# A change to a kernel

A Trainium2 kernel in raw Bass. Each change is traced through the code before it is run; then its result is given, and at the end why.

## The inputs

From the reference program:

~~~python
kernel_name = 'mk_flamingo_gated_d1_seqx_r4_f274e8'
~~~

The reference program's inputs, by name, type and shape:

~~~text
x: float32 [4, 512, 256]
ctx_1024: float32 [4, 512, 256]
g_xattn: float32 [1]
g_ffn: float32 [1]
L0_xattn_igate_kernel: float32 [768, 4]
L0_xattn_igate_bias: float32 [4]
L0_xattn_fgate_kernel: float32 [768, 4]
L0_xattn_fgate_bias: float32 [4]
L0_xattn_outnorm_scale: float32 [256]
L0_ffn_gate_w: float32 [9, 256]
L0_ffn_dyn_gate_w: float32 [8, 128, 256]
L0_ffn_dyn_up_w: float32 [8, 128, 256]
L0_ffn_dyn_down_w: float32 [8, 256, 128]
L0_ffn_sh_gate_w: float32 [1, 512, 256]
L0_ffn_sh_up_w: float32 [1, 512, 256]
L0_ffn_sh_down_w: float32 [1, 256, 512]
~~~

## The kernel

This version passes the check below. Parts that the changes do not touch are left out, as marked.

~~~python
import concourse.bass as bass
from concourse import mybir
from contextlib import ExitStack
def gated_mlstm_moe_block(nc, A, out):
    fp32, f32r, bf16, i32 = (mybir.dt.float32, mybir.dt.float32r, mybir.dt.bfloat16, mybir.dt.int32)
    ALU = mybir.AluOpType
    ACT = mybir.ActivationFunctionType
    AX = mybir.AxisListType
    P = 128
    B, SEQ, HD = 4, 512, 256
    NH, DH = 4, 64
    DA = DH + 1
    NC = SEQ // P
    NT = B * NC
    T = B * SEQ
    KH = HD // P
    E, EI = 8, 128
    SI = 512
    IC = SI // P
    CAP = 320
    EJ = 3
    EROWS = [128, 128, 64]
    NV = 5
    AHEAD = 14
    GAP = 2
    SHIFT = 4096.0
    DVE_HOT = (2, 2, 2, 3)
    HS = SEQ // 2
    NG = IC * 2
    HSTATS = (9, 17, 25, 30, 33)
    HNORM = (10, 18, 26, 31, 34)
    ADDX = (11, 19, 27, 32)
    STATS2 = (13, 21, 29, 35)
    NORM2 = (14, 22, 30, 36)
    X2T = (15, 23, 31, 37)
    ROUTE = (17, 25, 33, 38)
    CHOOSE = (18, 26, 34, 39)
    PICK = (19, 27, 35, 40)
    COUNT = (20, 28, 36, 41)
    CAPAC = (21, 29, 37, 42)
    ONEHOT = (22, 30, 38, 43)
    LISTS = (23, 31, 38, 45)
    GATEUP = (18, 26, 34, 42)
    DOWN = (24, 32, 40, 48)
    DSTEP = 2
    LAST = DOWN[B - 1] + DSTEP * NC + 1
    QSCALE = float(DH) ** -0.5
    NEG = -1.0e30
    ctx = ExitStack()
    with ctx:
        def sb(name, shape, dt=fp32):
            return ctx.enter_context(nc.sbuf_tensor(name, shape, dt))
        def sem(name):
            return ctx.enter_context(nc.semaphore(name))
        def bank(name):
            return ctx.enter_context(nc.psum_tensor(name, [P, 512], fp32))
        def order(h):
            return (h % 2) * 2 + h // 2
        def due(t, starts, count=1, every=1):
            return [(b, i) for b in range(B) for i in range(count) if starts[b] + i * every == t]
        def due_half(t, starts):
            return [(b, i) for b, i in due(t, starts, 2) if b < B - 1] + [(B - 1, 0)] * (starts[B - 1] == t)
        head_parts = [(b, 0, NC) for b in range(B - 1)] + [(B - 1, 0, NC // 2), (B - 1, NC // 2, NC)]
        def bc(ap, axis, n):
            ap = ap.unsqueeze(axis)
            shape = list(ap.shape)
            shape[axis] = n
            return ap.to_broadcast(shape)
        xs = sb("xs", [P, NT, HD])
        v_aug = sb("v_aug", [P, NT, NH, DA])
        kT = sb("kT", [P, KH, T])
        qT = sb("qT", [P, KH, T])
        x2T = sb("x2T", [P, KH, T])
        normed = sb("normed", [P, 2, NC, HD])
        wgu_sh = sb("wgu_sh", [P, 2, KH, SI])
        wd_sh = sb("wd_sh", [P, IC, HD])
        wgu_dyn = sb("wgu_dyn", [P, 2, E, KH, EI])
        wd_dyn = sb("wd_dyn", [P, E, HD])
        w_route = sb("w_route", [P, KH, E + 1])
        w_gates = sb("w_gates", [P, 3 * KH, 2 * NH])
        b_rows = sb("b_rows", [P, 2])
        w_rows = sb("w_rows", [P, 2 * KH, 2, 8, NH])
        g_pair = sb("g_pair", [P, 2])
        tanh_g = sb("tanh_g", [P, 2])
        half_gf = sb("half_gf", [P, 1])
        out_scale = sb("out_scale", [P, HD])
        ident = sb("ident", [P, P])
        ident_b = sb("ident_b", [P, P], bf16)
        tri_b = sb("tri_b", [P, P], bf16)
        ones_b = sb("ones_b", [P, P], bf16)
        causal_b = sb("causal_b", [P, NH, P], bf16)
        iota1 = sb("iota1", [P, P], bf16)
        tri_e = sb("tri_e", [P, E, E])
        row_of = sb("row_of", [P, NH, 32])
        head_of = sb("head_of", [P, NH])
        rep_of = sb("rep_of", [P, 8])
        is_a = sb("is_a", [P, 1])
        is_m = sb("is_m", [P, 1])
        is_hi = sb("is_hi", [P, 1])
        is_lo = sb("is_lo", [P, 1])
        hi_less_lo = sb("hi_less_lo", [P, 1])
        m_head = sb("m_head", [P, NH])
        a_head = sb("a_head", [P, NH])
        parity = sb("parity", [P, 2])
        par_sel = sb("par_sel", [P, P])
        pair_row = sb("pair_row", [P, B, 2])
        m_half = sb("m_half", [P, 16])
        act_sh = sb("act_sh", [P, 2, IC, SEQ])
        fmin, fabs, parts, u_row, w_row, n_row, av, av_lo = (act_sh[:, i // IC, i % IC, :] for i in range(2 * IC))
        fexp, av_hi = parts, fabs.bitcast(f32r)
        sig = sb("sig", [P, 2, SEQ])
# ... lines 112 to 161 left out
        before = sb("before", [P, NC, E])
# ... lines 163 to 175 left out
        sdyn = sb("sdyn", [P, NC])
        w_shared = sb("w_shared", [P, NT])
        tile_j = sb("tile_j", [P, NC * E])
        pk = sb("pk", [P, NC * E])
# ... lines 180 to 191 left out
        q_flat = qT[:, :, :].rearrange("p k t -> p (k t)")
        n_e = EJ * HD
        ek = KH * T // n_e
        rows = [(k_flat if e < ek else q_flat)[:, (e % ek) * n_e:(e % ek + 1) * n_e].rearrange("p (j h) -> p j h", j=EJ)
# ... lines 196 to 198 left out
        act_d = n_flat[:, 2 * KH * CAP:2 * (KH + 1) * CAP].rearrange("p (r s) -> p r s", r=2)
        s0_ps, s1_ps, d_ps, h_ps, t_ps, g_ps, u_ps, y_ps = (
            bank(s) for s in ("s0_ps", "s1_ps", "d_ps", "h_ps", "t_ps", "g_ps", "u_ps", "y_ps"))
        qk_ps = [s_[:, 0:2 * P] for s_ in (s0_ps, s1_ps)]
        far_ps = [s_[:, 2 * P:2 * P + 2 * DA] for s_ in (s0_ps, s1_ps)]
        kv_ps = h_ps[:, NH * DA:NH * DA + 2 * DA].rearrange("p (a d) -> p a d", a=2)
        gate_ps = [g_ps, u_ps, y_ps, h_ps]
        qt_ps = [(s0_ps, d_ps), (s1_ps, t_ps)]
        gu_ps = [g_ps, u_ps]
        def x2T_bank(b, k):
            return (s0_ps, s1_ps)[k] if b == B - 1 else t_ps
        def route_bank(b):
            return x2T_bank(b, 0)[:, 0:NC * (E + 1)].rearrange("p (c e) -> p c e", c=NC)
        near_ps = h_ps[:, 0:NH * DA].rearrange("p (h d) -> p h d", h=NH)
        csum_ps = t_ps[:, 64:64 + NC * E].rearrange("p (c e) -> p c e", c=NC)
        slots_ps = t_ps[:, 128:128 + E * EJ * NV]
        x2_dram = nc.dram_tensor("x2_rows", (T, HD), fp32, kind="Internal").ap()
# ... lines 216 to 246 left out
        uv_ready, state_ready, heads_ready = sem("uv_ready"), sem("state_ready"), sem("heads_ready")
        hvar_ready, hrstd_ready, z_ready, x1_ready = (
            sem("hvar_ready"), sem("hrstd_ready"), sem("z_ready"), sem("x1_ready"))
        hscale_ready, scale2_ready = sem("hscale_ready"), sem("scale2_ready")
        var2_ready, rstd2_ready, x2_ready = sem("var2_ready"), sem("rstd2_ready"), sem("x2_ready")
        x2T_psum, x2T_ready = sem("x2T_psum"), sem("x2T_ready")
        route_psum, route_read = sem("route_psum"), sem("route_read")
        lsh_ready, ex_ready = sem("lsh_ready"), sem("ex_ready")
        valid_ready, csum_psum, csum_read = sem("valid_ready"), sem("csum_psum"), sem("csum_read")
        t9_ready, e9_ready = sem("t9_ready"), sem("e9_ready")
        pk_ready, val_ready = sem("pk_ready"), sem("val_ready")
        onehot_ready, onehot_pool, slots_psum, slots_read = sem("onehot_ready"), sem("onehot_pool"), sem("slots_psum"), sem("slots_read")
        gu_psum, sig_ready, act_ready = sem("gu_psum"), sem("sig_ready"), sem("act_ready")
        y_psum, o_ready = sem("y_psum"), sem("o_ready")
        x2_stored = [sem(f"x2_stored{b}") for b in range(B)]
        o_stored = [sem(f"o_stored{b}") for b in range(B)]
        slots_ready = sem("slots_ready")
        gathered = [sem(f"gathered{e}") for e in range(E)]
        xgT_psum, xgT_ready = sem("xgT_psum"), sem("xgT_ready")
        dg_psum, du_psum, dsig_ready, dact_ready = (
            sem("dg_psum"), sem("du_psum"), sem("dsig_ready"), sem("dact_ready"))
        dy_psum, ys_ready = sem("dy_psum"), sem("ys_ready")
        added = sem("added")
        block = ctx.enter_context(nc.Block())
        @block.sync
        def _(sp):
            for b in range(B):
                sp.dma_start(xs[:, b * NC:(b + 1) * NC, :], x_v[b]).then_inc(x_in[b], 16)
                sp.dma_start(kT[:, :, b * SEQ:(b + 1) * SEQ], kT_v[b]).then_inc(k_in[b], 16)
            for b in range(B):
                sp.dma_start(v_aug[:, b * NC:(b + 1) * NC, :, 0:DH].rearrange("p c h d -> p (c h) d"),
                             v_v[b]).then_inc(v_in, 16)
            sp.wait_ge(ones_ready, 2)
            sp.dma_start(out[T:T + P, :], state[:, 0, :, :].rearrange("p i d -> p (i d)")[:, 0:HD]).then_inc(
                spare_zero, 16)
            sp.dma_start(wgu_sh[:, :, :, :], A["wgu_sh"]).then_inc(w_sh_in, 16)
            sp.dma_start(wd_sh[:, :, :], A["wd_sh"]).then_inc(w_sh_in, 16)
            sp.dma_start(wgu_dyn[:, :, :, :, :], A["wgu_dyn"]).then_inc(w_dyn_in, 16)
            sp.dma_start(wd_dyn[:, :, :], A["wd_dyn"]).then_inc(w_dyn_in, 16)
            for t in range(LAST):
                for b, _ in due(t, NORM2):
                    sp.wait_ge(x2_ready, b + 1)
                    sp.dma_start(x2_v[b], normed[:, b % 2, :, :]).then_inc(x2_stored[b], 16)
                for b, _ in due(t - DSTEP * NC, DOWN):
                    sp.wait_ge(o_ready, NC * (b + 1))
                    sp.dma_start(out_v[b], xs[:, b * NC:(b + 1) * NC, :]).then_inc(o_stored[b], 16)
            for b in range(B):
                sp.wait_ge(x2_stored[b], 16)
                sp.wait_ge(o_stored[b], 16)
            sp.wait_ge(added, 16 * E * EJ)
        @block.gpsimd
        def _(pool):
            done = [0]
            def step(ins):
                done[0] += 1
                ins.then_inc(pool_step, 1)
                pool.wait_ge(pool_step, done[0])
            pool.memset(m_half[:, :], -0.5)
            pool.memset(ones_b[:, :], 1.0)
            pool.memset(tri_b[:, :], 1.0)
            pool.memset(causal_b[:, :, :], 0.0)
            pool.memset(tri_e[:, :, :], 1.0)
            pool.memset(row_of[:, :, :], 0.0)
            pool.memset(slots[:, :, :, :], 0.0)
            pool.memset(carry[:, :], 0.0)
            pool.memset(carry_b[:, :], 0.0)
            pool.memset(keep9[:, :, :], 1.0)
            step(pool.memset(ident[:, :], 0.0))
            pool.affine_select(out=ident[:, :], in_=ident[:, :], compare_op=ALU.not_equal, fill=1.0, base=0,
                               pattern=[[-1, P]], channel_multiplier=1)
            step(pool.affine_select(out=row_of[:, :, :], in_=row_of[:, :, :], compare_op=ALU.not_equal, fill=1.0,
                                    base=0, pattern=[[-1, NH], [-4, 32]], channel_multiplier=1))
            pool.tensor_copy(ident_b[:, :], ident[:, :])
            pool.affine_select(out=tri_b[:, :], in_=tri_b[:, :], compare_op=ALU.is_ge, fill=0.0, base=0,
                               pattern=[[1, P]], channel_multiplier=-1)
            pool.affine_select(out=causal_b[:, :, :], in_=causal_b[:, :, :], compare_op=ALU.is_ge, fill=NEG, base=0,
                               pattern=[[0, NH], [1, P]], channel_multiplier=-1)
            pool.affine_select(out=tri_e[:, :, :], in_=tri_e[:, :, :], compare_op=ALU.is_gt, fill=0.0, base=0,
                               pattern=[[1, E], [-1, E]], channel_multiplier=0)
            pool.iota(iota1[:, :], pattern=[[1, P]], base=1, channel_multiplier=0,
                      allow_small_or_imprecise_dtypes=True)
            pool.iota(spare_row[:, :], pattern=[[0, 1]], base=T - int(SHIFT), channel_multiplier=1,
                      allow_small_or_imprecise_dtypes=True)
            pool.iota(val[:, :, 0:1], pattern=[[0, NT * E], [0, 1]], base=-int(SHIFT), channel_multiplier=NT,
                      allow_small_or_imprecise_dtypes=True)
            pool.iota(val[:, :, 1:2].rearrange("p (n e) v -> p n (e v)", e=E), pattern=[[1, NT], [0, E]],
                      base=0, channel_multiplier=0,
                      allow_small_or_imprecise_dtypes=True).then_inc(consts_ready, 1)
            def rsqrt(m, src, dst, ready, count, signal):
                pool.wait_ge(ready, count)
                pool.tensor_tensor(dst[:, 0:m], src[:, 0:m], m_half[:, 0:m], ALU.pow).then_inc(signal, 1)
            def scaled_v(n):
                b, c = divmod(n, NC)
                if n >= 2:
                    pool.wait_ge(near_psum, n - 1)
                pool.tensor_tensor(uv[:, n % 2, :, :], v_aug[:, n, :, :], bc(u_t[:, c, b, :], 2, DA),
                                   ALU.mult).then_inc(uv_ready, 1)
            def add_x(b, i):
                c = slice(i * NC // 2, (i + 1) * NC // 2)
                pool.wait_ge(z_ready, 2 * b + i + 1)
                if b == 0 and i == 0:
                    pool.wait_ge(tanh_ready, 1)
                z = heads[:, b % 2, c, :, 0:DH]
                xb = xs[:, b * NC:(b + 1) * NC, :].rearrange("p c (h d) -> p c h d", h=NH)[:, c, :, :]
                step(pool.tensor_tensor(z, z, bc(out_scale[:, :].rearrange("p (h d) -> p h d", h=NH), 1, NC // 2),
                                        ALU.mult))
                pool.tensor_tensor(xb, z, xb, ALU.add).then_inc(x1_ready, 1)
            def one_hots(b, c):
                pool.wait_ge(pk_ready, b + 1)
                if b >= 1:
                    pool.wait_ge(slots_psum, b)
                for m in range(c * E, (c + 1) * E):
                    last = pool.tensor_scalar(onehot[:, m, :], iota1[:, :], pk[:, m:m + 1], None, ALU.is_equal)
                last.then_inc(onehot_pool, 1)
# ... lines 361 to 366 left out
            scaled_v(0)
            for t in range(LAST):
                if t % 2 == 1 and (t + 1) // 2 < NT:
                    scaled_v((t + 1) // 2)
                for p, (b, c0, c1) in enumerate(head_parts):
                    if HSTATS[p] == t:
                        g = slice(c0 * NH, c1 * NH)
                        rsqrt((c1 - c0) * NH, var_eps[:, g], rstd[:, g], hvar_ready, p + 1, hrstd_ready)
                for u in due_half(t, ADDX):
                    add_x(*u)
                for b, _ in due(t, STATS2):
                    rsqrt(NC, var2, rstd2, var2_ready, b + 1, rstd2_ready)
                for b, _ in due(t, CAPAC):
                    for c in range(DVE_HOT[b], NC):
                        one_hots(b, c)
            def gather(first, last):
                for i in range(first, min(last, E * EJ)):
                    e, j = divmod(i, EJ)
                    pool.indirect_dma_start(
                        out=rows[e][0:EROWS[j], j, :], out_offset=None, in_=x2_dram[:, :],
                        in_offset=bass.IndirectOffsetOnAxis(ap=slot_g[0:EROWS[j], i:i + 1], axis=0),
                        bounds_check=T - 1, oob_is_err=False).then_inc(gathered[e], 16)
            def scatter_add(e):
                if e == 0:
                    pool.wait_ge(slots_ready, 2)
                pool.wait_ge(ys_ready, e + 1)
                if e >= 1:
                    pool.wait_ge(added, 16 * EJ * e)
                for j in range(EJ):
                    pool.indirect_dma_start(
                        out=out[:, :], out_offset=bass.IndirectOffsetOnAxis(
                            ap=slot_s[0:EROWS[j], e * EJ + j:e * EJ + j + 1], axis=0),
                        in_=rows[e][0:EROWS[j], j, :], in_offset=None,
                        bounds_check=T + P - 1, oob_is_err=True, compute_op=ALU.add).then_inc(added, 16)
# ... lines 401 to 411 left out
        def _(act):
            done = [0]
            def step(ins):
                done[0] += 1
                ins.then_inc(act_step, 1)
                act.wait_ge(act_step, done[0])
# ... lines 418 to 422 left out
            for i in range(B + 2):
                if i < B:
# ... lines 425 to 427 left out
                    for c in range(NC):
                        n = i * NC + c
                        last = act.activation(normed[:, i % 2, c, :], xs[:, n, :], ACT.Identity,
                                              scale=hscale[:, n:n + 1], bias=hshift[:, n:n + 1])
                    last.then_inc(q_ready, 1)
# ... lines 433 to 459 left out
            for dst, src, c0 in ((u_t, s0_ps, 0), (w_t, d_ps, 1), (n_t, h_ps, 0)):
                act.copy(dst[:, c0:NC, :, :],
                         src[:, :].rearrange("p (c b r) -> p c b r", c=NC, b=B)[:, c0:NC, :, 0:NH])
            act.copy(dec_t[:, :, :, :].rearrange("p b a c -> p (b a c)"), y_ps[:, 0:B * 2 * NC]).then_inc(cols_ready, 1)
            act.wait_ge(small_in, 16 * 5)
            act.activation(tanh_g[:, :], g_pair[:, :], ACT.Tanh).then_inc(tanh_ready, 1)
            def decay(n):
                act.wait_ge(d_psum, n + 1)
                if n >= 2:
                    act.wait_ge(c_ready, n - 1)
                act.activation(dexp[:, n % 2, :], d_ps[:, :], ACT.Exp).then_inc(dexp_ready, 1)
            def norm_heads(b, i):
                hb = heads[:, b % 2, :, :, :].rearrange("p c h d -> p (c h) d")
                act.wait_ge(hscale_ready, b + 1)
                for g in range(i * NC * NH // 2, (i + 1) * NC * NH // 2):
                    last = act.activation(hb[:, g, 0:DH], hb[:, g, 0:DH], ACT.Identity, scale=hscale[:, g:g + 1],
                                          bias=hshift[:, g:g + 1])
                last.then_inc(z_ready, 1)
            def norm_rows(b):
                act.wait_ge(scale2_ready, b + 1)
                if b >= 2:
                    act.wait_ge(x2_stored[b - 2], 16)
                    act.wait_ge(x2T_psum, KH * (b - 1))
                for c in range(NC):
                    last = act.activation(normed[:, b % 2, c, :], xs[:, b * NC + c, :], ACT.Identity,
                                          scale=scale2[:, c:c + 1], bias=shift2[:, c:c + 1])
                last.then_inc(x2_ready, 1)
            def copy_x2T(b, k):
                act.wait_ge(x2T_psum, KH * b + k + 1)
                act.copy(x2T[:, k, b * SEQ:(b + 1) * SEQ], x2T_bank(b, k)[:, :]).then_inc(x2T_ready, 1)
            def copy_route(b):
                act.wait_ge(route_psum, b + 1)
                if b >= 2:
                    act.wait_ge(t9_ready, b - 1)
                act.copy(logit[:, b % 2, :, :], route_bank(b)).then_inc(route_read, 1)
            def gate_sigmoid(b, i):
                m = NG * b + i
                act.wait_ge(gu_psum, m + 1)
                if m >= 2:
                    act.wait_ge(act_ready, m - 1)
                act.activation(sig[:, m % 2, 0:HS], gu_ps[m % 2][:, 0:HS], ACT.Tanh, scale=0.5).then_inc(sig_ready, 1)
            for t in range(LAST):
                if t % 2 == 0 and t // 2 < NT:
                    decay(t // 2)
                for u in due(t - 1, GATEUP, NG):
                    gate_sigmoid(*u)
                for u in due_half(t, HNORM):
                    norm_heads(*u)
                for b, _ in due(t, NORM2):
                    if b < B - 1:
                        norm_rows(b)
                for u in due(t, X2T, KH):
                    copy_x2T(*u)
                for b, _ in due(t, ROUTE):
                    copy_route(b)
                for b, _ in due(t, CHOOSE):
                    act.wait_ge(lsh_ready, b + 1)
                    act.activation(ex[:, :, :], lsh[:, :, :], ACT.Exp).then_inc(ex_ready, 1)
                for b, _ in due(t, CAPAC):
                    act.wait_ge(t9_ready, b + 1)
                    act.activation(e9[:, :, :], t9[:, :, :], ACT.Exp).then_inc(e9_ready, 1)
            def copy_xgT(e):
                act.wait_ge(xgT_psum, e + 1)
                if e >= 2:
                    act.wait_ge(du_psum, e - 1)
                act.copy(xgT[:, e % 2, 0, :], s0_ps[:, 0:CAP])
                act.copy(xgT[:, e % 2, 1, :], d_ps[:, 0:CAP]).then_inc(xgT_ready, 1)
            def weigh(e):
                act.wait_ge(dy_psum, e + 1)
                for j in range(EJ):
                    src = y_ps[:, j * HD:(j + 1) * HD] if j < 2 else t_ps[0:EROWS[2], 0:HD]
                    last = act.activation(rows[e][0:EROWS[j], j, :], src, ACT.Copy,
                                          scale=slot_w[0:EROWS[j], e * EJ + j:e * EJ + j + 1])
                last.then_inc(ys_ready, 1)
            for e in range(E + 1):
                if e < E:
                    copy_xgT(e)
                    act.wait_ge(dg_psum, e + 1)
                    if e >= 2:
                        act.wait_ge(dact_ready, e - 1)
                    act.activation(sig[:, e % 2, 0:CAP], g_ps[:, 0:CAP], ACT.Tanh, scale=0.5).then_inc(dsig_ready, 1)
                if e >= 1:
                    weigh(e - 1)
        @block.tensor
        def _(pe):
            pe.wait_ge(consts_ready, 1)
            def gates_k(b):
                pe.wait_ge(k_in[b], 16)
                for m in range(KH):
                    pe.matmul(gate_ps[b][0:64, :], w_rows[:, KH + m, :, :, :].rearrange("p q j h -> p (q j h)"),
                              kT[:, m, b * SEQ:(b + 1) * SEQ], start=(m == 0), stop=False)
            def gates_q(b):
                pe.wait_ge(qT_act, b + 1)
                pe.wait_ge(qT_dve, b + 1)
                for m in range(KH):
                    last = pe.matmul(gate_ps[b][0:64, :], w_rows[:, m, :, :, :].rearrange("p q j h -> p (q j h)"),
                                     qT[:, m, b * SEQ:(b + 1) * SEQ], start=False, stop=(m == KH - 1))
                last.then_inc(gates_psum, 1)
            for b in range(B):
                pe.wait_ge(q_ready, b + 1)
                if b >= 2:
                    pe.wait_ge(qT_act, b - 1)
                    pe.wait_ge(qT_dve, b - 1)
                for k, dst in enumerate(qt_ps[b % 2]):
                    for c in range(NC):
                        last = pe.transpose(dst[:, c * P:(c + 1) * P], normed[:, b % 2, c, k * P:(k + 1) * P],
# ... lines 566 to 577 left out
            pe.wait_ge(decsel_ready, 1)
            pe.matmul(y_ps[:, 0:B * 2 * NC], par_sel[:, :], dec_sel[:, :, :, :].rearrange("p b a c -> p (b a c)"),
                      start=True, stop=True).then_inc(cols_psum, 1)
            pe.wait_ge(drows_ready, 1)
# ... lines 582 to 585 left out
            def scores(n):
                b, c = divmod(n, NC)
                tok = slice(n * P, (n + 1) * P)
                r = slice(32 * b, 32 * b + 32)
                if n >= 1:
                    pe.wait_ge(dexp_ready, n)
                pe.matmul(d_ps[:, :], dl[r, c * P:(c + 1) * P], dr[r, c, :, :].rearrange("p h s -> p (h s)"),
                          start=True, stop=False)
                pe.matmul(d_ps[:, :], ident_b[:, :], causal_b[:, :, :].rearrange("p h s -> p (h s)"),
                          start=False, stop=True).then_inc(d_psum, 1)
                if n >= 1:
                    pe.wait_ge(far_ready, n)
                for h in range(NH):
                    g = slice(DH * (h % 2), DH * (h % 2) + DH)
                    i = h // 2
                    last = pe.matmul(qk_ps[h % 2][:, i * P:(i + 1) * P], kT[g, i, tok], qT[g, i, tok],
                                     start=True, stop=True)
                if c > 0:
                    pe.wait_ge(state_ready, n)
                    for i in range(2):
                        last = pe.matmul(far_ps[i], qT[:, i, tok], state[:, (n - 1) % 2, i, :], start=True, stop=True)
                last.then_inc(scores_psum, 1)
            def near(n):
                if n >= 0:
                    pe.wait_ge(c_ready, n + 1)
                    pe.wait_ge(state_ready, n + 1)
                if n >= 1:
                    pe.wait_ge(heads_ready, n)
                for h in range(NH if n >= 0 else 0):
                    last = pe.matmul(near_ps[:, h, :], cmat[:, n % 2, order(h) * P:(order(h) + 1) * P],
                                     v_aug[:, n, h, :], start=True, stop=True)
                if n + 1 < NT:
                    pe.wait_ge(uv_ready, n + 2)
                    for h in range(NH):
                        g = slice(DH * (h % 2), DH * (h % 2) + DH)
                        last = pe.matmul(kv_ps[g, h // 2, :], v_aug[:, n + 1, h, 0:DH], uv[:, (n + 1) % 2, h, :],
                                         start=True, stop=True)
                last.then_inc(near_psum, 1)
            def transpose_x2(b, k):
                pe.wait_ge(x2_ready, b + 1)
                if b == B - 1:
                    pe.wait_ge(far_ready, NT)
                elif k >= 1:
                    pe.wait_ge(x2T_ready, KH * b + k)
                elif b >= 1:
                    pe.wait_ge(slots_read, b)
                for c in range(NC):
                    last = pe.transpose(x2T_bank(b, k)[:, c * P:(c + 1) * P], normed[:, b % 2, c, k * P:(k + 1) * P],
                                        ident[:, :])
                last.then_inc(x2T_psum, 1)
            def route(b):
                pe.wait_ge(x2T_ready, KH * (b + 1))
                for c in range(NC):
                    s = slice((b * NC + c) * P, (b * NC + c + 1) * P)
                    for k in range(KH):
                        last = pe.matmul(route_bank(b)[:, c, :], x2T[:, k, s], w_route[:, k, :],
                                         start=(k == 0), stop=(k == KH - 1))
                last.then_inc(route_psum, 1)
            def count(b):
                pe.wait_ge(valid_ready, b + 1)
                pe.wait_ge(route_read, b + 1)
                if b >= 1:
                    pe.wait_ge(slots_read, b)
                pe.matmul(csum_ps, ones_b[:, :], bc(carry_b[:, :], 1, NC), start=True, stop=False)
                for k in range(1, NC):
                    pe.matmul(csum_ps[:, k:NC, :], ones_b[:, :], valid_b[:, 0:NC - k, :], start=False, stop=False)
                pe.matmul(csum_ps, tri_b[:, :], valid_b[:, :, :], start=False, stop=True).then_inc(csum_psum, 1)
            def list_slots(b):
                pe.wait_ge(onehot_ready, sum(DVE_HOT[:b + 1]))
                pe.wait_ge(onehot_pool, NC * (b + 1) - sum(DVE_HOT[:b + 1]))
                pe.wait_ge(val_ready, EJ * (b + 1))
                pe.wait_ge(csum_read, b + 1)
                for e in range(E):
                    for c in range(NC):
                        m = c * E + e
                        last = pe.matmul(slots_ps[:, e * EJ * NV:(e + 1) * EJ * NV], onehot[:, m, :],
                                         val_j[:, m, :, :].rearrange("p j v -> p (j v)"),
                                         start=(c == 0), stop=(c == NC - 1))
                last.then_inc(slots_psum, 1)
            def gate_up(b, i):
                m = NG * b + i
                s = slice(b * SEQ + (i // IC) * HS, b * SEQ + (i // IC + 1) * HS)
                w_i = slice((i % IC) * P, (i % IC + 1) * P)
                pe.wait_ge(x2T_ready, KH * (b + 1))
                if m == 0:
                    pe.wait_ge(w_sh_in, 32)
                if m >= 2:
                    pe.wait_ge(act_ready, m - 1)
                for w in range(2):
                    for k in range(KH):
                        last = pe.matmul(gu_ps[m % 2][:, w * HS:(w + 1) * HS], wgu_sh[:, w, k, w_i],
                                         x2T[:, k, s], start=(k == 0), stop=(k == KH - 1))
                last.then_inc(gu_psum, 1)
            def down(b, c):
                pe.wait_ge(act_ready, NG * b + IC * (c // (NC // 2) + 1))
                if b * NC + c >= 1:
                    pe.wait_ge(o_ready, b * NC + c)
                for i in range(IC):
                    last = pe.matmul(y_ps[:, 0:HD], act_sh[:, b % 2, i, c * P:(c + 1) * P], wd_sh[:, i, :],
                                     start=(i == 0), stop=(i == IC - 1))
                last.then_inc(y_psum, 1)
            for t in range(LAST):
                n = t // 2
                if t % 2 == 0 and n < NT:
                    scores(n)
                if t % 2 == 1 and n <= NT:
                    near(n - 1)
                for u in due(t, GATEUP, NG):
                    gate_up(*u)
                for u in due(t, DOWN, NC, DSTEP):
                    down(*u)
                for b, _ in due(t, COUNT):
                    count(b)
                for b, _ in due(t, LISTS):
                    list_slots(b)
                for u in due(t, X2T, KH):
                    transpose_x2(*u)
                for b, _ in due(t, ROUTE):
                    route(b)
            def spread(e):
                pe.wait_ge(gathered[e], 16 * EJ)
                if e >= 1:
                    pe.wait_ge(xgT_ready, e)
                for k, dst in ((0, s0_ps), (1, d_ps)):
                    for t in range(EJ):
                        m = EROWS[t]
                        last = pe.transpose(dst[:, t * P:t * P + m], rows[e][0:m, t, k * P:(k + 1) * P],
                                            ident[0:m, 0:m])
                last.then_inc(xgT_psum, 1)
            def expert_gate_up(e):
                pe.wait_ge(xgT_ready, e + 1)
                if e >= 1:
                    pe.wait_ge(dact_ready, e)
                for w, dst, signal in ((0, g_ps, dg_psum), (1, u_ps, du_psum)):
                    for k in range(KH):
                        last = pe.matmul(dst[:, 0:CAP], wgu_dyn[:, w, e, k, :], xgT[:, e % 2, k, :],
                                         start=(k == 0), stop=(k == KH - 1))
                    last.then_inc(signal, 1)
            def expert_down(e):
                pe.wait_ge(dact_ready, e + 1)
                if e >= 1:
                    pe.wait_ge(ys_ready, e)
                for t in range(EJ):
                    m = EROWS[t]
                    dst = y_ps[:, t * HD:(t + 1) * HD] if t < 2 else t_ps[0:m, 0:HD]
                    last = pe.matmul(dst, act_d[:, e % 2, t * P:t * P + m], wd_dyn[:, e, :], start=True, stop=True)
                last.then_inc(dy_psum, 1)
            pe.wait_ge(w_dyn_in, 32)
            pe.wait_ge(o_ready, NT)
            pe.wait_ge(slots_read, B)
            spread(0)
            for e in range(E):
                expert_gate_up(e)
# ... lines 739 to 742 left out
        def _(dve):
            done = [0]
            def step(ins):
                done[0] += 1
                ins.then_inc(dve_step, 1)
                dve.wait_ge(dve_step, done[0])
            def count(ins):
                done[0] += 1
                ins.then_inc(dve_step, 1)
                return done[0]
            stats_done = [0]
            def variance(m, width, eps, mean=mean):
                dve.tensor_tensor(st_s[:, 0:m], st[:, 0:m, 1], st[:, 0:m, 4], ALU.add)
                dve.tensor_tensor(st_v[:, 0:m], st[:, 0:m, 2], st[:, 0:m, 5], ALU.add)
                step(dve.tensor_tensor(st_d[:, 0:m], st[:, 0:m, 1], st[:, 0:m, 4], ALU.subtract))
                dve.tensor_scalar(mean[:, 0:m], st_s[:, 0:m], 0.5, None, ALU.mult)
                dve.tensor_scalar(st_v[:, 0:m], st_v[:, 0:m], 1.0 / width, eps, ALU.mult, ALU.add)
                step(dve.scalar_tensor_tensor(out=st_d2[:, 0:m], in0=st_d[:, 0:m], scalar=0.25, in1=st_d[:, 0:m],
                                              op0=ALU.mult, op1=ALU.mult))
# ... lines 762 to 765 left out
            def gate_weights():
                dve.wait_ge(small_in, 16 * 5)
                for m in range(KH):
                    for q in range(2):
                        wq, wk, wv = (bc(w_gates[:, m + KH * i, q * NH:(q + 1) * NH], 1, 8) for i in range(3))
                        dve.tensor_copy(w_rows[:, m, q, :, :], wq)
                        last = dve.tensor_tensor(w_rows[:, KH + m, q, :, :], wk, wv, ALU.add)
                last.then_inc(gate_w_ready, 1)
# ... lines 774 to 791 left out
            for i in range(B + 2):
                if i < B:
                    dve.wait_ge(x_in[i], 16)
                    for c in range(NC):
                        last = dve.bn_stats(st[:, c, :], xs[:, i * NC + c, :])
                    step(last)
                    cols = slice(i * NC, (i + 1) * NC)
                    variance(NC, HD, 1e-5, mean[:, cols])
                    dve.tensor_tensor(var_eps[:, cols], st_v[:, 0:NC], st_d2[:, 0:NC], ALU.add).then_inc(var1_ready, 1)
                if 1 <= i <= B:
# ... lines 802 to 822 left out
            step(dve.scalar_tensor_tensor(out=a_row[:, :], in0=gi_row[:, :], scalar=b_rows[:, 0:1], in1=cs[:, :],
                                          op0=ALU.add, op1=ALU.subtract))
            step(dve.tensor_tensor_scan(m_row[:, :], ones_row[:, :], a_row[:, :], -3.0e38, ALU.mult, ALU.max))
            dve.tensor_tensor(dec_row[:, 1:NC], m_row[:, P - 1:(NC - 1) * P:P], m_row[:, 2 * P - 1:NC * P:P],
                              ALU.subtract)
# ... lines 828 to 849 left out
            def decay_scores(n):
                b, c = divmod(n, NC)
                dve.wait_ge(scores_psum, n + 1)
                dve.wait_ge(dexp_ready, n + 1)
# ... lines 854 to 868 left out
            def new_state(n):
                b, c = divmod(n, NC)
                dve.wait_ge(near_psum, n + 1)
                if n == 0:
                    dve.wait_ge(spare_zero, 16)
                if n >= 2:
                    dve.wait_ge(scores_psum, n)
                if c == 0 or c == NC - 1:
                    for a in range(2):
                        g, d = slice(DH * a, DH * a + DH), slice(DA * a, DA * a + DA)
                        last = dve.tensor_copy(state[g, n % 2, :, d], kv_ps[g, :, :])
                    last.then_inc(state_ready, 1)
                else:
                    dve.wait_ge(state_ready, n)
                    for i in range(2):
                        for a in range(2):
                            g, d = slice(DH * a, DH * a + DH), slice(DA * a, DA * a + DA)
                            last = dve.scalar_tensor_tensor(
                                out=state[g, n % 2, i, d], in0=state[g, (n - 1) % 2, i, d],
                                scalar=dec_t[g, b, i, c:c + 1], in1=kv_ps[g, i, :], op0=ALU.mult, op1=ALU.add)
                    last.then_inc(state_ready, 1)
            def join(n):
                b, c = divmod(n, NC)
                dve.wait_ge(near_psum, n + 2)
                dve.wait_ge(far_ready, n + 1)
                if b >= 2 and c == 0:
                    dve.wait_ge(x1_ready, 2 * (b - 1))
                dve.scalar_tensor_tensor(
                    out=heads[:, b % 2, c, :, :].rearrange("p h d -> p (h d)"),
                    in0=far[:, n % 2, :, :].rearrange("p h d -> p (h d)"), scalar=QSCALE,
                    in1=h_ps[:, 0:NH * DA], op0=ALU.mult, op1=ALU.add).then_inc(heads_ready, 1)
                dve.wait_ge(heads_ready, n + 1)
                for h in range(NH):
                    last = dve.bn_stats(st_h[:, c * NH + h, :], heads[:, b % 2, c, h, 0:DH])
                stats_done[0] = count(last)
            def head_stats(p, b, c0, c1):
# ... lines 905 to 907 left out
                a_sum = count(dve.scalar_tensor_tensor(out=den[:, g], in0=hb[:, :, DH], scalar=-1.0, in1=hb[:, :, DH],
                                                       op0=ALU.mult, op1=ALU.max))
                dve.wait_ge(dve_step, stats_done[0])
                sums = count(dve.tensor_tensor(st_s[:, g], st_h[:, g, 1], st_h[:, g, 4], ALU.add))
                dve.wait_ge(dve_step, a_sum)
                a_max = count(dve.tensor_tensor(den[:, g].rearrange(ch, h=NH), den[:, g].rearrange(ch, h=NH),
                                                n_t[:, c0:c1, b, :], ALU.max))
                difs = count(dve.tensor_tensor(st_d[:, g], st_h[:, g, 1], st_h[:, g, 4], ALU.subtract))
                m2 = count(dve.tensor_tensor(st_v[:, g], st_h[:, g, 2], st_h[:, g, 5], ALU.add))
# ... lines 917 to 931 left out
            def head_norm(p, b, c0, c1):
# ... lines 933 to 939 left out
                if p < B:
                    shift.then_inc(hscale_ready, 1)
                    return
                step(shift)
                hb = heads[:, b % 2, :, :, :].rearrange("p c h d -> p (c h) d")
# ... lines 945 to 948 left out
                z = heads[:, b % 2, c0:c1, :, 0:DH]
                xb = xs[:, b * NC + c0:b * NC + c1, :].rearrange("p c (h d) -> p c h d", h=NH)
                step(dve.tensor_tensor(z, z, bc(out_scale[:, :].rearrange("p (h d) -> p h d", h=NH), 1, c1 - c0),
                                       ALU.mult))
                dve.tensor_tensor(xb, z, xb, ALU.add).then_inc(x1_ready, 1)
            def norm2_stats(b):
                dve.wait_ge(x1_ready, 2 * (b + 1))
                for c in range(NC):
                    last = dve.bn_stats(st[:, c, :], xs[:, b * NC + c, :])
                step(last)
                variance(NC, HD, 1e-5, mean2)
                dve.tensor_tensor(var2[:, :], st_v[:, 0:NC], st_d2[:, 0:NC], ALU.add).then_inc(var2_ready, 1)
            def norm2(b):
                dve.wait_ge(rstd2_ready, b + 1)
                if b == B - 1:
                    dve.wait_ge(x2_stored[b - 2], 16)
                    dve.wait_ge(x2T_psum, KH * (b - 1))
                    for c in range(NC):
                        last = dve.tensor_scalar(normed[:, b % 2, c, :], xs[:, b * NC + c, :], mean2[:, c:c + 1],
                                                 rstd2[:, c:c + 1], ALU.subtract, ALU.mult)
                    last.then_inc(x2_ready, 1)
                    return
                if b >= 1:
                    dve.wait_ge(x2_ready, b)
# ... lines 973 to 975 left out
            def choose(b):
                lg = logit[:, b % 2, :, 0:E]
                pq = "p (c i) j -> p c i j"
                dve.wait_ge(route_read, b + 1)
                maxed = count(dve.tensor_reduce(lmax[:, :], lg, AX.X, ALU.max))
                absed = count(dve.scalar_tensor_tensor(out=labs[:, :, :], in0=lg, scalar=-1.0, in1=lg, op0=ALU.mult,
                                                       op1=ALU.max))
                li, lj = bc(lg, 3, E), bc(lg, 2, E)
                pd4, pm4 = (t[:, :, :].rearrange(pq, c=NC) for t in (pd, pm))
# ... lines 985 to 987 left out
                dve.wait_ge(dve_step, absed)
                amax = count(dve.tensor_tensor(pm4, bc(labs[:, :, :], 2, E), bc(labs[:, :, :], 3, E), ALU.max))
                flat = "p m j -> p (m j)"
                tri = bc(tri_e[:, :, :].rearrange("p i j -> p (i j)"), 1, NC)
# ... lines 992 to 1008 left out
            def pick(b):
# ... lines 1010 to 1024 left out
                dve.wait_ge(dve_step, dens)
                dens = count(dve.tensor_scalar(mden[:, :, :], mden[:, :, :], 1e-30, None, ALU.max))
                dve.wait_ge(dve_step, less)
                chosen = count(dve.scalar_tensor_tensor(out=valid[:, :, :].rearrange(ce),
# ... lines 1029 to 1047 left out
            def capacity(b):
# ... lines 1049 to 1071 left out
                dve.wait_ge(dve_step, masked)
                step(dve.tensor_reduce(lmax[:, :], l9[:, :, :], AX.X, ALU.max))
                dve.tensor_tensor(t9[:, :, :], l9[:, :, :], bc(lmax[:, :], 2, E + 1), ALU.subtract).then_inc(t9_ready, 1)
            def weights(b):
# ... lines 1076 to 1079 left out
                routed = count(dve.tensor_reduce(sdyn[:, :], e9[:, :, 0:E], AX.X, ALU.add))
                dve.wait_ge(dve_step, inverse)
                scale = count(dve.tensor_scalar(rsum[:, :], rsum[:, :], half_gf[:, :], None, ALU.mult))
                kept = count(dve.tensor_tensor(rw[:, :, :], rw[:, :, :], kf, ALU.mult))
                dve.wait_ge(dve_step, scale)
                step(dve.tensor_tensor(sdyn[:, :], sdyn[:, :], rsum[:, :], ALU.mult))
                step(dve.tensor_tensor(rw[:, :, :], rw[:, :, :], bc(sdyn[:, :], 2, E), ALU.mult))
                rf = rw[:, :, :].rearrange("p c e -> p (c e)")
                vb = val[:, b * NC * E:(b + 1) * NC * E, :]
                if b >= 1:
                    dve.wait_ge(slots_psum, b)
                step(dve.tensor_copy(vb[:, :, 2], rf))
                step(dve.tensor_tensor(res[:, :], rf, vb[:, :, 2], ALU.subtract))
                part = count(dve.tensor_copy(vb[:, :, 3], res[:, :]))
                dve.tensor_tensor(w_shared[:, b * NC:(b + 1) * NC], e9[:, :, E], rsum[:, :], ALU.mult)
                dve.wait_ge(dve_step, part)
                step(dve.tensor_tensor(res[:, :], res[:, :], vb[:, :, 3], ALU.subtract))
                step(dve.tensor_copy(vb[:, :, 4], res[:, :]))
                for j in range(EJ):
                    dve.scalar_tensor_tensor(out=val_j[:, :, j, :], in0=bc(tile_j[:, :], 2, NV), scalar=float(j),
                                             in1=vb, op0=ALU.is_equal,
                                             op1=ALU.mult).then_inc(val_ready, 1)
            def one_hots(b, c):
                m = slice(c * E, (c + 1) * E)
                dve.tensor_tensor(onehot[:, m, :], bc(iota1[:, :], 1, E), bc(pk[:, m], 2, P),
                                  ALU.is_equal).then_inc(onehot_ready, 1)
            def add_slots(b):
                dve.wait_ge(slots_psum, b + 1)
                sf = slots[:, :, :, :].rearrange("p e j v -> p (e j v)")
                dve.tensor_tensor(sf, sf, slots_ps, ALU.add).then_inc(slots_read, 1)
                dve.wait_ge(slots_read, b + 1)
            def silu_mul(b, i):
                m = NG * b + i
                dve.wait_ge(sig_ready, m + 1)
                if b >= 2 and i == 0:
                    dve.wait_ge(y_psum, NC * (b - 1))
                step(dve.scalar_tensor_tensor(out=sig[:, m % 2, 0:HS], in0=sig[:, m % 2, 0:HS], scalar=1.0,
                                              in1=gu_ps[m % 2][:, 0:HS], op0=ALU.add, op1=ALU.mult))
                dve.tensor_tensor(act_sh[:, b % 2, i % IC, (i // IC) * HS:(i // IC + 1) * HS], sig[:, m % 2, 0:HS],
                                  gu_ps[m % 2][:, HS:2 * HS], ALU.mult).then_inc(act_ready, 1)
            def shared_out(b, c):
                n = b * NC + c
                dve.wait_ge(y_psum, n + 1)
                dve.scalar_tensor_tensor(out=xs[:, n, :], in0=y_ps[:, 0:HD], scalar=w_shared[:, n:n + 1],
                                         in1=xs[:, n, :], op0=ALU.mult, op1=ALU.add).then_inc(o_ready, 1)
            for t in range(LAST):
                n = t // 2
                if t % 2 == 0 and n < NT:
                    decay_scores(n)
                if t % 2 == 1 and 1 <= n <= NT:
                    join(n - 1)
                if t % 2 == 1 and n < NT:
                    new_state(n)
                for u in due(t - 1, GATEUP, NG):
                    silu_mul(*u)
                for u in due(t - 1, DOWN, NC, DSTEP):
                    shared_out(*u)
                for p, part in enumerate(head_parts):
                    if HSTATS[p] == t:
                        head_stats(p, *part)
                for p, part in enumerate(head_parts):
                    if HNORM[p] == t:
                        head_norm(p, *part)
                for b, _ in due(t, STATS2):
                    norm2_stats(b)
                for b, _ in due(t, NORM2):
                    norm2(b)
                for b, _ in due(t, CHOOSE):
                    choose(b)
                for b, _ in due(t, PICK):
                    pick(b)
                for b, _ in due(t, CAPAC):
                    capacity(b)
                    weights(b)
                for b, _ in due(t, ONEHOT):
                    for c in range(DVE_HOT[b]):
                        one_hots(b, c)
                for b, _ in due(t, LISTS):
                    add_slots(b)
                if t == LISTS[B - 1]:
                    sl = slots[:, :, :, :].rearrange("p e j v -> p (e j) v")
                    dve.tensor_tensor(slot_w[:, :], sl[:, :, 3], sl[:, :, 4], ALU.add)
                    step(dve.tensor_tensor(slot_id[:, :], sl[:, :, 0], sl[:, :, 1], ALU.add))
                    step(dve.tensor_scalar(slot_id[:, :], slot_id[:, :], SHIFT, None, ALU.add))
                    dve.tensor_scalar(slot_g[:, :], slot_id[:, :], float(T - 1), None, ALU.min).then_inc(slots_ready, 1)
                    step(dve.tensor_scalar(spare[:, :], slot_id[:, :], SHIFT, spare_row[:, :], ALU.is_ge, ALU.mult))
                    dve.tensor_tensor(slot_w[:, :], slot_w[:, :], sl[:, :, 2], ALU.add)
                    dve.tensor_tensor(slot_s[:, :], slot_id[:, :], spare[:, :], ALU.add).then_inc(slots_ready, 1)
            for e in range(E):
                dve.wait_ge(dsig_ready, e + 1)
                step(dve.scalar_tensor_tensor(out=sig[:, e % 2, 0:CAP], in0=sig[:, e % 2, 0:CAP], scalar=1.0,
                                              in1=g_ps[:, 0:CAP], op0=ALU.add, op1=ALU.mult))
                dve.wait_ge(du_psum, e + 1)
                if e >= 2:
                    dve.wait_ge(dy_psum, e - 1)
                dve.tensor_tensor(act_d[:, e % 2, :], sig[:, e % 2, 0:CAP], u_ps[:, 0:CAP],
                                  ALU.mult).then_inc(dact_ready, 1)
def kernel(**inputs):
    import numpy as np
# ... lines 1179 to 1181 left out
    P, KH = 128, 2
    def lay(t):
        return np.ascontiguousarray(t)
    x = a["x"].reshape(16, P, 256).transpose(1, 0, 2)
    ctx = a["ctx_1024"].reshape(16, P, 256).transpose(1, 0, 2)
# ... lines 1187 to 1189 left out
    laid = {
# ... lines 1191 to 1193 left out
        "wgu_sh": lay(sh.reshape(2, 512, KH, P).transpose(3, 0, 2, 1)),
        "wd_sh": lay(a["L0_ffn_sh_down_w"][0].reshape(256, 4, P).transpose(2, 1, 0)),
        "wgu_dyn": lay(dyn.reshape(2, 8, P, KH, P).transpose(4, 0, 1, 3, 2)),
        "wd_dyn": lay(a["L0_ffn_dyn_down_w"].transpose(2, 0, 1)),
        "w_route": lay(a["L0_ffn_gate_w"].reshape(9, KH, P).transpose(2, 1, 0)),
        "w_gates": lay(gates.reshape(3 * KH, P, 8).transpose(1, 0, 2)),
        "b_rows": lay(np.tile(np.stack([a["L0_xattn_igate_bias"], a["L0_xattn_fgate_bias"]], axis=1), (32, 1))),
# ... lines 1201 to 1205 left out
    aps = {k: nc.dram_tensor(f"in_{k}", v.shape, fp32, kind="ExternalInput").ap() for k, v in laid.items()}
    out = nc.dram_tensor("out_rows", (2048 + P, 256), fp32, kind="ExternalOutput").ap()
    gated_mlstm_moe_block(nc, aps, out)
    r = run(nc, [{f"in_{k}": v for k, v in laid.items()}], core_ids=[0])
    return r.results[0]["out_rows"][:2048].reshape(P, 16, 256).transpose(1, 0, 2).reshape(4, 512, 256)
~~~

## The check

Each version is built for the chip and then run in the instruction-level simulator with its race detector on. The run must end, and the outputs must be finite and agree with the reference within bounds. A version can fail by a data race, a semaphore race, a deadlock, NaN or inf, wrong values, a read of memory that it has not written, or a refusal by the build. The simulator fills memory that was never written with NaN and refuses most reads of bytes that still belong to an earlier tile. The race detector takes semaphore waits and drains, with what follows from them, as order. Queue order serves between TensorE's matmuls and transposes, except in the row-tile case below; on another engine it does not order a compute instruction's write after an earlier compute instruction's read, whatever the distance. It also counts as data races, when nothing orders them, two engines on one PSUM bank and 32-partition quadrant, reads included; two matmuls from different row tiles of one tiling mode into one bank and quadrant; and two Pool instructions in which different Q7 cores both read or both write the same 16 partitions, the cores being counted from each operand's start partition. A wait on an engine's compute instruction covers its earlier compute instructions. Most reads of SBUF or PSUM bytes last written under another tensor's name are refused, padding included.

## Change 1, to the kernel above

~~~diff
--- before.py
+++ after.py
@@ -40,10 +40,15 @@
     CAPAC = (21, 29, 37, 42)
     ONEHOT = (22, 30, 38, 43)
     LISTS = (23, 31, 38, 45)
-    GATEUP = (18, 26, 34, 42)
-    DOWN = (24, 32, 40, 48)
-    DSTEP = 2
-    LAST = DOWN[B - 1] + DSTEP * NC + 1
+    GATEUP = (18, 26, 34, 40)
+    GRATE = (1, 1, 1, 2)
+    DOWN = (24, 32, 40, 44)
+    DSTEP = (2, 2, 2, 1)
+    gate_up_at = [GATEUP[b] + i // GRATE[b] for b in range(B) for i in range(NG)]
+    act_at = gate_up_at[1:] + [gate_up_at[-1] + 1]
+    down_at = [DOWN[b] + c * DSTEP[b] for b in range(B) for c in range(NC)]
+    store_at = [down_at[NC * b + NC - 1] + 2 for b in range(B)]
+    LAST = max(down_at[-1], act_at[-1]) + 3
     QSCALE = float(DH) ** -0.5
     NEG = -1.0e30
     ctx = ExitStack()
@@ -58,6 +63,8 @@
             return (h % 2) * 2 + h // 2
         def due(t, starts, count=1, every=1):
             return [(b, i) for b in range(B) for i in range(count) if starts[b] + i * every == t]
+        def at(t, times, count):
+            return [divmod(u, count) for u, when in enumerate(times) if when == t]
         def due_half(t, starts):
             return [(b, i) for b, i in due(t, starts, 2) if b < B - 1] + [(B - 1, 0)] * (starts[B - 1] == t)
         head_parts = [(b, 0, NC) for b in range(B - 1)] + [(B - 1, 0, NC // 2), (B - 1, NC // 2, NC)]
@@ -287,7 +294,7 @@
                 for b, _ in due(t, NORM2):
                     sp.wait_ge(x2_ready, b + 1)
                     sp.dma_start(x2_v[b], normed[:, b % 2, :, :]).then_inc(x2_stored[b], 16)
-                for b, _ in due(t - DSTEP * NC, DOWN):
+                for b, _ in due(t, store_at):
                     sp.wait_ge(o_ready, NC * (b + 1))
                     sp.dma_start(out_v[b], xs[:, b * NC:(b + 1) * NC, :]).then_inc(o_stored[b], 16)
             for b in range(B):
@@ -501,7 +508,7 @@
             for t in range(LAST):
                 if t % 2 == 0 and t // 2 < NT:
                     decay(t // 2)
-                for u in due(t - 1, GATEUP, NG):
+                for u in at(t, act_at, NG):
                     gate_sigmoid(*u)
                 for u in due_half(t, HNORM):
                     norm_heads(*u)
@@ -678,10 +685,10 @@
                 last.then_inc(gu_psum, 1)
             def down(b, c):
                 pe.wait_ge(act_ready, NG * b + IC * (c // (NC // 2) + 1))
-                if b * NC + c >= 1:
-                    pe.wait_ge(o_ready, b * NC + c)
+                if b * NC + c >= 2:
+                    pe.wait_ge(o_ready, b * NC + c - 1)
                 for i in range(IC):
-                    last = pe.matmul(y_ps[:, 0:HD], act_sh[:, b % 2, i, c * P:(c + 1) * P], wd_sh[:, i, :],
+                    last = pe.matmul(y_ps[:, (c % 2) * HD:(c % 2 + 1) * HD], act_sh[:, b % 2, i, c * P:(c + 1) * P], wd_sh[:, i, :],
                                      start=(i == 0), stop=(i == IC - 1))
                 last.then_inc(y_psum, 1)
             for t in range(LAST):
@@ -690,9 +697,9 @@
                     scores(n)
                 if t % 2 == 1 and n <= NT:
                     near(n - 1)
-                for u in due(t, GATEUP, NG):
+                for u in at(t, gate_up_at, NG):
                     gate_up(*u)
-                for u in due(t, DOWN, NC, DSTEP):
+                for u in at(t, down_at, NC):
                     down(*u)
                 for b, _ in due(t, COUNT):
                     count(b)
@@ -1120,7 +1127,7 @@
             def shared_out(b, c):
                 n = b * NC + c
                 dve.wait_ge(y_psum, n + 1)
-                dve.scalar_tensor_tensor(out=xs[:, n, :], in0=y_ps[:, 0:HD], scalar=w_shared[:, n:n + 1],
+                dve.scalar_tensor_tensor(out=xs[:, n, :], in0=y_ps[:, (c % 2) * HD:(c % 2 + 1) * HD], scalar=w_shared[:, n:n + 1],
                                          in1=xs[:, n, :], op0=ALU.mult, op1=ALU.add).then_inc(o_ready, 1)
             for t in range(LAST):
                 n = t // 2
@@ -1130,9 +1137,9 @@
                     join(n - 1)
                 if t % 2 == 1 and n < NT:
                     new_state(n)
-                for u in due(t - 1, GATEUP, NG):
+                for u in at(t, act_at, NG):
                     silu_mul(*u)
-                for u in due(t - 1, DOWN, NC, DSTEP):
+                for u in at(t - 1, down_at, NC):
                     shared_out(*u)
                 for p, part in enumerate(head_parts):
                     if HSTATS[p] == t:
~~~

### Trace

**Step 1. The hunks.**
- Constants: GATEUP[3] goes 42→40 and DOWN[3] 48→44. GRATE is added, DSTEP becomes a tuple, and the lists `gate_up_at`, `act_at`, `down_at`, `store_at` and a new LAST are built.
- `at(t, times, count)` returns (b, i) pairs in index order among those due in tick t.
- sync: the output store is keyed by `store_at`; it still waits `o_ready`.
- ACT: `gate_sigmoid` is keyed by `act_at` (semaphores gu_psum, act_ready, sig_ready).
- PE `down`: its wait is relaxed from o_ready >= n to o_ready >= n-1, for n >= 2. The output goes to half c % 2 of `y_ps`.
- PE loop: `gate_up` and `down` are keyed by the new lists.
- DVE `shared_out` reads half c % 2 of `y_ps`.
- DVE loop: `silu_mul` is keyed by `act_at`, `shared_out` by `down_at` one tick later.

**Step 2. The lists by number.** `gate_up_at` is 18..25 for b=0, 26..33 for b=1 and 34..41 for b=2. For b=3 it is 40,40,41,41,42,42,43,43. `down_at` is 24,26,28,30; 32,34,36,38; 40,42,44,46; 44,45,46,47. `store_at` is 32,40,48,49. LAST is max(47,44)+3 = 50, so ticks run to 49. All stores, sigmoids and `shared_out` calls (the last in tick 48) fall inside. No item is dropped.

The lists are not monotone, however. b=2 still has m=22 at tick 40 and m=23 at tick 41, while b=3 starts at 40. `down_at` also mixes b=2 (44, 46) with b=3 (44..47). Steps 5 and 6 return to this.

**Step 3. The shared bank.** `bank("y_ps")` is `[P, 512]` fp32, which is 2048 bytes per partition, exactly one bank. The halves `0:256` and `256:512` therefore lie in one bank on all four quadrants. The Trainium skill's PSUM page states that a TensorE write and a VectorE read on one bank and quadrant collide even at disjoint columns. The check counts such an unordered pair as a data race. Question: does anything order `down(n)` against `shared_out(n-1)`?

Old wait: `pe.wait_ge(o_ready, b * NC + c)`, so `down(n)` followed `shared_out(n-1)`. New wait: n=0 and n=1 have none, n=2 waits o_ready >= 1, and n=15 waits o_ready >= 14. The named wait covers only n-2.

**Step 4. First pair, traced for an indirect order.** `down(0)` is issued in PE tick 24 and raises y_psum to 1. `shared_out(0)` is in DVE tick 25, after `join(11)`, `new_state(12)` and the tick's `silu_mul`. `down(1)` is in PE tick 26. PE's waits between the two downs are these:
- Tick 25, `near(11)`: c_ready 12, state_ready 12, heads_ready 11, uv_ready 13. These belong to chunk 11 work on DVE and to a Pool product for chunk 12.
- Tick 25, `gate_up` m=7: act_ready >= 6, which is `silu_mul` of m=5.
- Tick 26, `scores(13)`: dexp_ready 13 (ACT's `decay(12)`), far_ready 13, and state_ready 13, raised by `new_state(12)`. That DVE instruction stands before `shared_out(0)`. The lines raising far_ready lie in an omitted part; its count of 13 belongs to chunk 12, and `decay_scores(12)` is in DVE tick 24.
- Tick 26, `gate_up` m=8: act_ready >= 7, raised by `silu_mul` m=6 (`act_at[6]` = 25), which DVE issues before `shared_out` in that tick. x2T_ready >= 4 comes from ACT's tick 23 copies.
- Tick 26, `down(1)`: act_ready >= 4 only.

None of these covers `shared_out(0)`. In the other direction, `shared_out(0)` waits y_psum >= 1, which covers `down(0)` and not `down(1)`. PE writes columns 256:512 while DVE may read columns 0:256 of the same bank. This pair is unordered: a PSUM bank conflict.

The last batch shows it more plainly. `down(13)` in tick 45 waits o_ready >= 12 while `shared_out(12)` starts as soon as y_psum is 13. Both become runnable together.

**Step 5. Order of `gate_up` around tick 40.** PE issues m=22, 24, 25 in tick 40, then 23, 26, 27 in tick 41. `act_at` is `gate_up_at[1:]`, so m=21→40, m=22→41, m=23→40, m=24→40. ACT and DVE therefore take 21, 23, 24, 22.

Counts: after `gate_up(22)`, gu_psum is 23. After `silu_mul(21)`, act_ready is 22. PE's `gate_up(24)` waits act_ready >= 23. The next `silu_mul` is m=23, waiting sig_ready >= 24. The sigmoid for m=23 waits gu_psum >= 24. PE, ACT and DVE wait on each other, and no other printed line raises these three semaphores. If the run gets that far it hangs at tick 40.

**Step 6. Order of `down` at ticks 44 to 46.** Tick 44 gives n=10 then n=12. `down(12)` waits o_ready >= 11, and `shared_out` in tick 45 runs n=10 first. Then n=12 waits y_psum >= 13, while PE has issued only 12 downs after n=12 (n=11 is in tick 46). That is a further misordering, met after step 5.

**Step 7. Stores and operands.** The store for b waits o_ready >= NC(b+1). For b=0 (4) and b=1 (8) the counts are still in order. `y_ps` halves of 256 fp32 are legal matmul outputs, and `shared_out` has one PSUM input beside the SBUF `xs`. Nothing here is refused by the build.

**Step 8. Weighing.** Two faults hold on every schedule. The bank conflict between `down(1)` and `shared_out(0)` lies at ticks 25 and 26 of the first batch. The three-engine hang lies at tick 40. The race is met first, because the run passes ticks 25 and 26 well before the hang. The forecast is a data race on the bank of `y_ps`, with deadlock as the second candidate should the race be reported only at the end.

Verdict before the run: it fails with a data race (chance of passing: 2 in 100).

### Result

The version failed with a data race.

~~~text
PsumBankConflict: PSUM bank conflict (core 0): PE WRITE(y_ps) and the earlier DVE READ(y_ps) both use PSUM bank 7, partitions 0-31, and nothing orders them: the earlier instruction is DVE instruction #378 and engine PE is only synchronized with DVE instructions through #377.
Prior Instruction I-2635 : DVE TensorScalarPtr wait:S[y_psum]>=1 out=[dt.float32@xs_set:[[4096, 128], [1, 256]]] in=[dt.float32@y_ps_set:[[512, 128], [1, 256]], dt.float32@w_shared_set:[[16, 128], [1, 1]], dt.float32@xs_set:[[4096, 128], [1, 256]]] op0=AluOpType.mult reverse0=False op1=AluOpType.add reverse1=False apply_transpose=False is_tensor_scalar_addr=False is_scalar_tensor_tensor=True is_tensor_tensor_scan=False negate_second_output=False  update:S[o_ready]++1
Current Instruction I-1392 :  PE Matmult wait:S[act_ready]>=4 out=[dt.float32@y_ps_set+256:[[512, 128], [1, 256]]] in=[dt.float32@wd_sh_set:[[1024, 128], [1, 256]], dt.float32@act_sh_set+128:[[4096, 128], [1, 128]]] start_tensor_calc=True stop_tensor_calc=False tile_size=(128, 128) tile_position=(0, 0) 
~~~

## Trying a fix

Step 4 found it: DVE #378 is `shared_out(0)`, I-1392 `down(1)` writing `y_ps_set+256` in bank 7. Before batch 3, one bank needs `o_ready >= n`; there, free `d_ps` can alternate. Steps 5 and 6's order needs batch 2 finished before batch 3.

~~~diff
--- before.py
+++ after.py
@@ -42,7 +42,7 @@
     LISTS = (23, 31, 38, 45)
     GATEUP = (18, 26, 34, 40)
-    GRATE = (1, 1, 1, 2)
+    GRATE = (1, 1, 2, 2)
     DOWN = (24, 32, 40, 44)
-    DSTEP = (2, 2, 2, 1)
+    DSTEP = (2, 2, 1, 1)
     gate_up_at = [GATEUP[b] + i // GRATE[b] for b in range(B) for i in range(NG)]
     act_at = gate_up_at[1:] + [gate_up_at[-1] + 1]
@@ -213,4 +213,6 @@
         qt_ps = [(s0_ps, d_ps), (s1_ps, t_ps)]
         gu_ps = [g_ps, u_ps]
+        def y_bank(b, c):
+            return d_ps if b == B - 1 and c % 2 == 1 else y_ps
         def x2T_bank(b, k):
             return (s0_ps, s1_ps)[k] if b == B - 1 else t_ps
@@ -686,8 +688,10 @@
             def down(b, c):
                 pe.wait_ge(act_ready, NG * b + IC * (c // (NC // 2) + 1))
-                if b * NC + c >= 2:
-                    pe.wait_ge(o_ready, b * NC + c - 1)
+                if b == B - 1 and c == 1:
+                    pe.wait_ge(dexp_ready, NT)
+                if b * NC + c >= 1:
+                    pe.wait_ge(o_ready, b * NC + c - (1 if b == B - 1 and c >= 1 else 0))
                 for i in range(IC):
-                    last = pe.matmul(y_ps[:, (c % 2) * HD:(c % 2 + 1) * HD], act_sh[:, b % 2, i, c * P:(c + 1) * P], wd_sh[:, i, :],
+                    last = pe.matmul(y_bank(b, c)[:, 0:HD], act_sh[:, b % 2, i, c * P:(c + 1) * P], wd_sh[:, i, :],
                                      start=(i == 0), stop=(i == IC - 1))
                 last.then_inc(y_psum, 1)
@@ -1128,5 +1132,5 @@
                 n = b * NC + c
                 dve.wait_ge(y_psum, n + 1)
-                dve.scalar_tensor_tensor(out=xs[:, n, :], in0=y_ps[:, (c % 2) * HD:(c % 2 + 1) * HD], scalar=w_shared[:, n:n + 1],
+                dve.scalar_tensor_tensor(out=xs[:, n, :], in0=y_bank(b, c)[:, 0:HD], scalar=w_shared[:, n:n + 1],
                                          in1=xs[:, n, :], op0=ALU.mult, op1=ALU.add).then_inc(o_ready, 1)
             for t in range(LAST):
~~~

Single-bank downs again follow the preceding read; batch 3 alternates `y_ps` and `d_ps`, with `dexp_ready >= 16` freeing `d_ps` and `o_ready >= 16` protecting it before `spread(0)`. Batch 2 now takes gate-up ticks 34 to 37 and down ticks 40 to 43, so every list ascends before batch 3 at 40 and 44. The remaining risk is a wait cycle in the denser ticks or an unseen `d_ps` use; neither appears in the printed code. Chance of passing: 88 in 100.

The patched version passed the check.

The run confirms that the bank conflict is gone, though not on a chip. The patch cures it, giving up the overlap of `down` with the previous `shared_out` in batches 0 to 2. The tick hunks were not tested alone. The `dexp_ready` guard does not free `d_ps` by itself: `near(15)` in tick 33 already waits `state_ready >= 16`, which `new_state(15)` raises after DVE has waited for `dexp_ready >= 16`. "needs batch 2 finished before batch 3" is too strong: the counts need index order, and `silu_mul` m=23 still runs in tick 40. Calling `d_ps` free rests partly on left-out lines.

## Why change 1 failed

The checker's bank rule decides. The Trainium skill's PSUM page agrees: a TensorE write and a VectorE read on one bank and quadrant collide even at disjoint columns. Before the change, `pe.wait_ge(o_ready, b * NC + c)` put each `down` after the previous `shared_out`. A chip would be harmed whenever the accesses overlap in time: that page reports `PSUM_COLLISION` and mostly wrong data for the reader.

The trace in hindsight. The forecast was right; steps 3 and 4 decided it.

Step 4 has four false statements. It counts `heads_ready` 11 as chunk 11 work, but `join(10)` raises it, for chunk 10; it covers no `shared_out` either. "PE's waits between the two downs are these" omits `transpose_x2(1, 1)` in tick 24 and `route(1)` in tick 25, whose waits lead to ACT and cover no `shared_out`. "ACT's tick 23 copies" is wrong: tick 23 gives `x2T_ready` 3, tick 24 gives 4. "Both become runnable together" is wrong: `shared_out(12)` needs `y_psum` 13, which only `down(13)` supplies, and that needs `o_ready` 12.

Step 5's hang recounts correctly, but no run reached it. The patched version lacks it: PE issues m=23 in tick 37 and m=24 in tick 40, and n=11 in tick 43 before n=12 in tick 44. Step 4 left `far_ready`'s omitted source open.

To carry over. When a change splits one PSUM bank by columns and relaxes a wait, check that accesses by two different engines to the same bank and quadrant, reads included, are still ordered, directly or through other waits. When batches are made to overlap in tick lists, also check that items still come in the order the semaphore counts assume.
